# Layer norm, causal attention and top-two mixture of experts with residual

A Trainium2 kernel in Tile, and a series of changes to it. Each change is traced through the code, then its result is given.

A start-up part loads x, layer-normalises each batch into xnT, computes router logits with gate, and looks AHEAD steps into the attention maxima. The main loop runs 160 steps: each weighs score tiles of one group of four heads, takes one chunk of the expert stream from the generator behind extra() except in the seven steps of alone, and advances the generator route by one yield until it ends. Route ranks the tokens per expert, scatters their rows to slots in DRAM and writes expert and weight; routed blocks then load weights by expert index and store into results, which are gathered and added to x_sb. Short-lived PSUM results share the two slots of tag "mi" in mi_ps. Tile derives the semaphores from the accesses to each tile, and manual dependencies make every slots load wait for all the sends.

## The reference

~~~python
import numpy as np
import jax
import jax.numpy as jnp
def _softmax(x, axis=-1):
    return jax.nn.softmax(x, axis=axis)
def _gelu(x):
    return jax.nn.gelu(x, approximate=True)
def _silu(x):
    return jax.nn.silu(x)
def _sigmoid(x):
    return jax.nn.sigmoid(x)
def _layernorm(x, axis=-1, eps=1e-05):
    m = jnp.mean(x, axis=axis, keepdims=True)
    v = jnp.var(x, axis=axis, keepdims=True)
    return (x - m) / jnp.sqrt(v + eps)
def _scatter_add(tgt, idx, src, axis=0):
    return tgt.at[idx].add(src)
def _segment_sum(src, seg, n):
    return jax.ops.segment_sum(src, seg, n)
kernel_name = 'mk_prb_d1_jaxref_r8_bfec6f'
def setup_inputs(seed: int=0):
    np.random.seed(seed)
    _w = jnp.asarray
    def _L0_attn_setup():
        import jax, jax.numpy as jnp
        import numpy as np
        HEAD_NUM = 16
        NEG_BIG = 1000000.0
        key = jax.random.key(seed)
        ks = jax.random.split(key, 5)
        E = 128
        B, S = (1, 512)
        x = jax.random.normal(ks[0], (B, S, E), dtype=jnp.float32)
        W1 = jax.random.normal(ks[1], (E, 3 * E), dtype=jnp.float32) * (1.0 / np.sqrt(E))
        b1 = jax.random.normal(ks[2], (3 * E,), dtype=jnp.float32) * 0.02
        Wp = jax.random.normal(ks[3], (E, E), dtype=jnp.float32) * (1.0 / np.sqrt(E))
        bp = jax.random.normal(ks[4], (E,), dtype=jnp.float32) * 0.02
        return {'x': x, 'W1': W1, 'b1': b1, 'Wp': Wp, 'bp': bp}
    _L0_attn_in = _L0_attn_setup()
    def _L0_ffn_setup():
        import jax, jax.numpy as jnp
        import numpy as np
        TOP_K = 2
        def _ffn(x, gw, uw, dw):
            return jax.nn.silu(x @ gw.T) * (x @ uw.T) @ dw.T
        key = jax.random.key(seed)
        ks = jax.random.split(key, 8)
        w = lambda k, shape: jax.random.normal(k, shape, jnp.float32) * 0.02
        return dict(x=jax.random.normal(ks[0], (4, 256, 128), jnp.float32), gate_w=w(ks[1], (8, 128)), expert_gate=w(ks[2], (8, 352, 128)), expert_up=w(ks[3], (8, 352, 128)), expert_down=w(ks[4], (8, 128, 352)), shared_gate=w(ks[5], (352, 128)), shared_up=w(ks[6], (352, 128)), shared_down=w(ks[7], (128, 352)))
    _L0_ffn_in = _L0_ffn_setup()
    _d = {'L0_attn_x': _L0_attn_in['x'], 'L0_attn_W1': _L0_attn_in['W1'], 'L0_attn_b1': _L0_attn_in['b1'], 'L0_attn_Wp': _L0_attn_in['Wp'], 'L0_attn_bp': _L0_attn_in['bp'], 'L0_ffn_gate_w': _L0_ffn_in['gate_w'], 'L0_ffn_expert_gate': _L0_ffn_in['expert_gate'], 'L0_ffn_expert_up': _L0_ffn_in['expert_up'], 'L0_ffn_expert_down': _L0_ffn_in['expert_down'], 'L0_ffn_shared_gate': _L0_ffn_in['shared_gate'], 'L0_ffn_shared_up': _L0_ffn_in['shared_up'], 'L0_ffn_shared_down': _L0_ffn_in['shared_down']}
    _x0 = _d['L0_attn_x']
    _d['L0_attn_x'] = jax.random.normal(jax.random.fold_in(jax.random.key(seed), 1), (8, 512, 128), dtype=_x0.dtype)
    del _x0
    return _d
def reference(L0_attn_x, L0_attn_W1, L0_attn_b1, L0_attn_Wp, L0_attn_bp, L0_ffn_gate_w, L0_ffn_expert_gate, L0_ffn_expert_up, L0_ffn_expert_down, L0_ffn_shared_gate, L0_ffn_shared_up, L0_ffn_shared_down):
    def _L0_attn_ref(x, W1, b1, Wp, bp):
        import jax, jax.numpy as jnp
        import numpy as np
        HEAD_NUM = 16
        NEG_BIG = 1000000.0
        B, S, E = x.shape
        H = HEAD_NUM
        d = E // H
        dk = jnp.asarray(d, x.dtype) ** 0.5
        h = x @ W1 + b1
        h = jnp.swapaxes(h.reshape(B, S, H, 3 * d), 1, 2)
        q, k, v = (h[..., :d], h[..., d:2 * d], h[..., 2 * d:])
        w = jnp.einsum('bhqd,bhkd->bhqk', q, k) / dk
        mask = jnp.tril(jnp.ones((S, S), dtype=x.dtype))
        w = jax.nn.softmax(w * mask - (1.0 - mask) * NEG_BIG, axis=-1)
        a = jnp.einsum('bhqk,bhkd->bhqd', w, v)
        a = jnp.swapaxes(a, 1, 2).reshape(B, S, E)
        return a @ Wp + bp
    def _L0_ffn_ref(x, gate_w, expert_gate, expert_up, expert_down, shared_gate, shared_up, shared_down):
        import jax, jax.numpy as jnp
        import numpy as np
        TOP_K = 2
        def _ffn(x, gw, uw, dw):
            return jax.nn.silu(x @ gw.T) * (x @ uw.T) @ dw.T
        B, S, H = x.shape
        xf = x.reshape(-1, H)
        T = xf.shape[0]
        E = expert_gate.shape[0]
        shared = _ffn(xf, shared_gate, shared_up, shared_down)
        logits = xf @ gate_w.T
        probs = jax.nn.softmax(logits, axis=-1)
        topw, topi = jax.lax.top_k(probs, TOP_K)
        topw = topw / (topw.sum(-1, keepdims=True) + 1e-20)
        comb = jnp.zeros((T, E), xf.dtype).at[jnp.arange(T)[:, None], topi].add(topw)
        def body(acc, ws):
            gw, uw, dw, wcol = ws
            return (acc + _ffn(xf, gw, uw, dw) * wcol[:, None], None)
        routed, _ = jax.lax.scan(body, jnp.zeros_like(xf), (expert_gate, expert_up, expert_down, comb.T))
        return (shared + routed).reshape(B, S, H)
    x = L0_attn_x
    xn = _layernorm(x, axis=-1)
    x = x + _L0_attn_ref(xn, L0_attn_W1, L0_attn_b1, L0_attn_Wp, L0_attn_bp) + _L0_ffn_ref(xn, L0_ffn_gate_w, L0_ffn_expert_gate, L0_ffn_expert_up, L0_ffn_expert_down, L0_ffn_shared_gate, L0_ffn_shared_up, L0_ffn_shared_down)
    return x
_drawn_inputs = setup_inputs
def setup_inputs(seed=0):
    import zlib
    import numpy as np
    out = dict(_drawn_inputs(seed))
    spreads = {}
    factors = {'L0_attn_b1': 17.328,
     'L0_attn_bp': 15.961,
     'L0_ffn_gate_w': 8.0,
     'L0_ffn_expert_gate': 8.0,
     'L0_ffn_expert_up': 8.0,
     'L0_ffn_expert_down': 8.0,
     'L0_ffn_shared_gate': 5.959,
     'L0_ffn_shared_up': 5.908,
     'L0_ffn_shared_down': 5.937}
    for name, (base, spread) in spreads.items():
        noise = np.random.default_rng([zlib.crc32(name.encode()), seed]).standard_normal(out[name].shape)
        drawn = base * np.exp(spread * noise) if base else spread * noise
        out[name] = jnp.asarray(drawn.astype(out[name].dtype))
    for name, factor in factors.items():
        out[name] = (out[name] * factor).astype(out[name].dtype)
    return out
~~~

## The kernel

This version passes the check below.

~~~python
import struct
from contextlib import ExitStack
from functools import partial
import concourse.bass as bass
import concourse.tile as tile
from concourse import mybir
from concourse.bass import ds, ts
from concourse.masks import make_identity
from concourse._compat import with_exitstack
F32 = mybir.dt.float32
I32 = mybir.dt.int32
BF16 = mybir.dt.bfloat16
AF = mybir.ActivationFunctionType
ALU = mybir.AluOpType
AX = mybir.AxisListType
PSUM = bass.MemoryType.PSUM
PE = mybir.EngineType.PE
SP = mybir.EngineType.SP
DVE = mybir.EngineType.DVE
ACT = mybir.EngineType.Activation
DRAM = bass.MemoryType.DRAM
SYNC = mybir.DependencyInfo(mybir.DependencyClass.Sync, mybir.DependencyReason.DATA)
P = 128
B, S, E = 8, 512, 128
H, D = 16, 8
NC = S // P
NT = B * NC
NG = H // 4
HH = H // 2
NU = 3
NV = 2
AHEAD = 8
EARLY = 9
NE = 8
FF = 352
NF = 3
FP = NF * P
TOPK = 2
NP = TOPK * NT * P
BLK = P
MB = 2
PAIR = MB * BLK
NB = (NP // BLK + NE - 1 + MB - 1) // MB * MB
LAG = 3
EPS = 1e-5
MASKED = -1e30
PAIR_OF_ONES = struct.unpack("<f", b"\x80\x3f\x80\x3f")[0]
QK = 9 * D
@with_exitstack
def attn_moe_kernel(
    ctx: ExitStack,
    tc: tile.TileContext,
    x: bass.AP,
    w1q: bass.AP,
    w1k: bass.AP,
    bq: bass.AP,
    bk: bass.AP,
    w1v: bass.AP,
    bv: bass.AP,
    wp: bass.AP,
    bp: bass.AP,
    gate_w: bass.AP,
    w_exp: bass.AP,
    out: bass.AP,
):
    nc = tc.nc
    const = ctx.enter_context(tc.tile_pool(name="const", bufs=1))
    ctx.enter_context(tc.manual_schedule(engines={PE, DVE, ACT, SP}))
    eps_sb = const.tile([P, 1], F32, name="eps_sb")
    nc.vector.memset(eps_sb, EPS)
    x_sb = const.tile([P, NT, E], F32, name="x_sb")
    w1q_sb = const.tile([E, P], F32, name="w1q_sb")
    w1k_sb = const.tile([E, P], F32, name="w1k_sb")
    bq_sb = const.tile([P, 1], F32, name="bq_sb")
    bk_sb = const.tile([P, 1], F32, name="bk_sb")
    w1v_sb = const.tile([E, H * D], F32, name="w1v_sb")
    bv_sb = const.tile([P, H, D], F32, name="bv_sb")
    gate_sb = const.tile([E, NE], F32, name="gate_sb")
    ws_sb = const.tile([P, 3 * FP], F32, name="ws_sb")
    wp_sb = const.tile([E, E], F32, name="wp_sb")
    bp_sb = const.tile([P, E], F32, name="bp_sb")
    def load_x(b):
        nc.sync.dma_start(x_sb[:, ts(b, NC), :], x[b].rearrange("(c p) e -> p c e", p=P))
    root = const.tile([P, 1], F32, name="root")
    nc.scalar.activation(root, eps_sb, AF.Sqrt)
    load_x(0)
    nc.sync.dma_start(w1q_sb, w1q)
    nc.sync.dma_start(w1k_sb, w1k)
    nc.scalar.dma_start(gate_sb, gate_w)
    nc.scalar.dma_start(bq_sb, bq)
    nc.scalar.dma_start(bk_sb, bk)
    nc.scalar.dma_start(w1v_sb, w1v)
    load_x(1)
    nc.sync.dma_start(bv_sb.rearrange("p h d -> p (h d)"), bv.to_broadcast([P, H * D]))
    for b in range(2, B):
        load_x(b)
    nc.sync.dma_start(ws_sb, w_exp[NE])
    ident = const.tile([P, P], F32, name="ident")
    make_identity(nc, ident)
    v_ext = []
    for i in range(NV):
        t = const.tile([P, NC, H, 32], F32, name=f"v_ext{i}")
        v_ext.append(t)
    qs, ks = [], []
    for i in range(NU):
        q = const.tile([P, HH, S], BF16, name=f"qs{i}")
        k = const.tile([P, HH, S], BF16, name=f"ks{i}")
        qs.append(q)
        ks.append(k)
    nc.gpsimd.memset(ks[0][64:96].rearrange("p h s -> p (h s)").bitcast(F32), PAIR_OF_ONES)
    for t in v_ext:
        nc.gpsimd.memset(t, 0.0)
        nc.gpsimd.memset(t[:, :, :, D : D + 1], 1.0)
    mask_q = const.tile([P, P], BF16, name="mask_q")
    mask_k = const.tile([P, P], BF16, name="mask_k")
    for m, sign in ((mask_q, 1), (mask_k, -1)):
        nc.gpsimd.memset(m, 0.0)
        nc.gpsimd.affine_select(
            out=m, in_=m, pattern=[[-sign, P]], compare_op=ALU.is_ge, fill=MASKED,
            base=0, channel_multiplier=sign,
        )
    ident16 = const.tile([P, P], BF16, name="ident16")
    nc.scalar.copy(ident16, ident)
    ones16 = const.tile([P, P], BF16, name="ones16")
    nc.gpsimd.memset(ones16, 1.0)
    before = const.tile([P, P], BF16, name="before")
    nc.gpsimd.affine_select(
        out=before, in_=ones16, pattern=[[1, P]], compare_op=ALU.is_gt, fill=0.0,
        base=0, channel_multiplier=-1,
    )
    count_i = const.tile([P, NB], I32, name="count_i")
    nc.gpsimd.iota(count_i, pattern=[[1, NB]], base=0, channel_multiplier=0)
    rank = const.tile([P, NE], F32, name="rank")
    for e in range(NE):
        nc.vector.memset(rank[:, e : e + 1], float(NE - e))
    upto = const.tile([P, NE, NE], F32, name="upto")
    nc.gpsimd.memset(upto, 1.0)
    nc.gpsimd.affine_select(
        out=upto, in_=upto, pattern=[[1, NE], [-1, NE]], compare_op=ALU.is_ge, fill=0.0,
        base=0, channel_multiplier=0,
    )
    xnT = const.tile([E, NT * P], F32, name="xnT")
    rows_attT = const.tile([P, NT * P], F32, name="rows_attT")
    rows = rows_attT.rearrange("p (t e) -> p t e", e=E)
    attT = rows_attT
    weight = const.tile([P, TOPK, NT], F32, name="weight")
    slot = const.tile([P, TOPK, NT], I32, name="slot")
    expert = const.tile([P, NB], I32, name="expert")
    dram1 = ctx.enter_context(tc.tile_pool(name="dram1", bufs=1, space=DRAM))
    slots = dram1.tile([NB * BLK, E], F32, name="slots")
    results = dram1.tile([NB * BLK, E], F32, name="results")
    def pool(name, bufs, **kw):
        return ctx.enter_context(tc.tile_pool(name=name, bufs=bufs, **kw))
    dram = pool("scratch", 2, space=DRAM)
    qk = pool("qk", 1)
    at = pool("at", 2)
    pr = pool("prob", 4)
    hid = pool("hid", 2)
    res = pool("res", 3)
    w_ps = pool("w_ps", 1, space=PSUM)
    m_ps = pool("m_ps", 1, space=PSUM)
    av_ps = pool("av_ps", 1, space=PSUM)
    gu_ps = pool("gu_ps", 1, space=PSUM)
    mi_ps = pool("mi_ps", 2, space=PSUM)
    def misc(shape, name, dtype=F32):
        return mi_ps.tile(shape, dtype, tag="mi", name=name)
    a_sb, in_dram, parts_of = {}, {}, {}
    def project_qk(b, i):
        if i == 0:
            p_new = qk.tile([P, 2, 3, S], BF16, name="parts")
            r_new = qk.tile([P, 2, S], F32, name="rest")
            parts_of[b] = p_new, r_new
        parts, rest = parts_of[b]
        w, bias = ((w1q_sb, bq_sb), (w1k_sb, bk_sb))[i]
        ps = misc([P, S], "qk_ps")
        nc.tensor.matmul(ps, lhsT=w, rhs=xnT[:, ts(b, S)], start=True, stop=True)
        nc.scalar.activation(parts[:, i, 0, :], ps, AF.Identity, bias=bias)
        nc.vector.scalar_tensor_tensor(
            rest[:, i, :], ps, bias, parts[:, i, 0, :], ALU.add, ALU.subtract
        )
    def split_qk(b, i):
        parts, rest = parts_of[b]
        nc.scalar.copy(parts[:, i, 1, :], rest[:, i, :])
        nc.vector.tensor_tensor(parts[:, i, 2, :], rest[:, i, :], parts[:, i, 1, :], ALU.subtract)
        if i == 0:
            dq = dram.tile([3, D * H, S], BF16, name="dq")
            nc.sync.dma_start(dq.rearrange("p m s -> m p s"), parts[:, 0])
            in_dram[b] = (dq.rearrange("p (d h) s -> (p d) h s", h=H),)
        else:
            dk = dram.tile([5, D * H, S], BF16, name="dk")
            nc.sync.dma_start(dk[:3].rearrange("p m s -> m p s"), parts[:, 1])
            nc.sync.dma_start(dk[3:].rearrange("p m s -> m p s"), parts[:, 1, :2])
            in_dram[b] += (dk.rearrange("p (d h) s -> (p d) h s", h=H),)
    def project_v(b):
        ps = misc([P, NC, H, D], "v_ps")
        for c in range(NC):
            nc.tensor.matmul(
                ps[:, c].rearrange("p h d -> p (h d)"),
                lhsT=xnT[:, ts(b * NC + c, P)], rhs=w1v_sb, start=True, stop=True,
            )
        nc.vector.tensor_tensor(
            v_ext[b % NV][:, :, :, :D], ps,
            bv_sb.unsqueeze(1).to_broadcast([P, NC, H, D]), ALU.add,
        )
    def fetch(u):
        b, half = divmod(u, 2)
        heads = ds(half * HH, HH)
        rows_q, rows_k = in_dram[b]
        for r in range(3):
            at_ = slice(24 * r, 24 * r + 24)
            nc.sync.dma_start(qs[u % NU][at_], rows_q[:, heads])
            d = nc.sync.dma_start(ks[u % NU][at_], rows_k[8 * r : 8 * r + 24, heads])
        return d.ins
    def scores(out_, n, jj, i, queries):
        u, h = n // 2 % NU, n % 2 * 4 + jj
        q, k = qs[u][:, h, :], ks[u][:, h, :]
        if queries:
            lhsT, rhs = q[:QK, ts(i, P)], k[:QK, : (i + 1) * P]
        else:
            lhsT, rhs = k[: QK + 3, ts(i, P)], q[: QK + 3, i * P :]
        nc.tensor.matmul(out_, lhsT=lhsT, rhs=rhs, start=True, stop=False)
    def masked(out_, m):
        nc.tensor.matmul(out_, lhsT=ident16, rhs=m, start=False, stop=True)
    TILES = [("wide", 0), ("wide", 2), ("mixed", 0), ("mixed", 2), ("half", 0)]
    NTILES = len(TILES)
    def fill(n, kind, j, queries):
        ps = (m_ps if queries else w_ps).tile([P, 2, S], F32, name="sc" if queries else "scT")
        m = mask_q if queries else mask_k
        by_width = {(i + 1) * P if queries else S - i * P: i for i in range(NC)}
        def diagonal(w):
            return w - P if queries else 0
        for t in range(2):
            if kind == "half":
                for u in range(2):
                    scores(ps[:, t, ts(u, 2 * P)], n, 2 * t + u, by_width[2 * P], queries)
                    at_ = u * 2 * P + diagonal(2 * P)
                    masked(ps[:, t, at_ : at_ + P], m)
                continue
            at_ = 0
            for w in (S,) if kind == "wide" else (3 * P, P):
                scores(ps[:, t, at_ : at_ + w], n, j + t, by_width[w], queries)
                d = at_ + diagonal(w)
                masked(ps[:, t, d : d + P], m)
                at_ += w
        return ps
    row_max = {}
    def maxima(n, kind, j):
        ps = fill(n, kind, j, True)
        if (kind, j) == TILES[0]:
            m_new = at.tile([P, 4, NC], F32, name="row_max")
            row_max[n] = m_new
        m = row_max[n]
        if kind == "wide":
            found = [(ps, m[:, j : j + 2, 3])]
        elif kind == "mixed":
            found = [
                (ps[:, :, : 3 * P], m[:, j : j + 2, 2]),
                (ps[:, :, 3 * P :], m[:, j : j + 2, 0]),
            ]
        else:
            found = [(ps.rearrange("p t (u k) -> p (t u) k", u=2), m[:, :, 1])]
        for x_, out_ in found:
            nc.vector.tensor_reduce(out_, x_, AX.X, ALU.max)
    def shift_parts(n):
        m = row_max.pop(n).rearrange("p j c -> p (j c)")
        parts = at.tile([P, 3, 16], BF16, name="m_parts")
        rest = at.tile([P, 16], F32, name="m_rest")
        nc.vector.scalar_tensor_tensor(parts[:, 0], m, -2.0, m, ALU.mult, ALU.add)
        nc.vector.scalar_tensor_tensor(rest, m, -1.0, parts[:, 0], ALU.mult, ALU.subtract)
        nc.vector.scalar_tensor_tensor(parts[:, 1], rest, 2.0, rest, ALU.mult, ALU.subtract)
        nc.vector.tensor_tensor(parts[:, 2], rest, parts[:, 1], ALU.subtract)
        return parts
    def shift(n, parts):
        ps = misc([48, P], "mT_ps", BF16)
        nc.tensor.transpose(ps, parts.rearrange("p r m -> p (r m)"), ident16)
        mT = at.tile([48, P], BF16, name="mT")
        nc.vector.tensor_copy(mT, ps)
        for r in range(3):
            nc.sync.dma_start(
                qs[n // 2 % NU][QK + r : QK + r + 1, ts(n % 2, 4), :].rearrange(
                    "o h (c s) -> o (h c) s", s=P
                ),
                mT[ts(r, 16)],
            )
    def weigh(n, kind, j):
        ps = fill(n, kind, j, False)
        pT = pr.tile([P, 2, S], F32, name="pT")
        nc.scalar.activation(pT, ps, AF.Exp, scale=D**-0.5)
        return pT
    def attend(n, tiles, av):
        b, g = divmod(n, NG)
        def add(jj, c, weights):
            nc.tensor.matmul(
                av[32 * jj : 32 * jj + 32, c * P :], lhsT=v_ext[b % NV][:, c, 4 * g + jj, :],
                rhs=weights, start=(c == 0), stop=(c == NC - 1), skip_group_check=True,
            )
        heads = [(j + t, pT[:, t]) for _, j, pT in reversed(tiles) for t in range(2)]
        kind = tiles[0][0]
        if kind == "wide":
            for jj, w in heads:
                add(jj, 0, w)
        elif kind == "mixed":
            for jj, w in heads:
                add(jj, 1, w[:, : 3 * P])
            for jj, w in heads:
                add(jj, 3, w[:, 3 * P :])
        else:
            for t, w in heads:
                for u in range(2):
                    add(2 * t + u, 2, w[:, ts(u, 2 * P)])
    group_sums = {}
    def evacuate(n, av):
        o_sb = at.tile([P, S], F32, name="o_sb")
        nc.scalar.copy(o_sb, av)
        group_sums[n] = o_sb
    def divide(n):
        b, g = divmod(n, NG)
        o_sb = group_sums.pop(n)
        ot = misc([P, NC, 4, 32], "ot")
        for c in range(NC):
            nc.tensor.transpose(ot[:, c].rearrange("p j s -> p (j s)"), o_sb[:, ts(c, P)], ident)
        rden = at.tile([P, NC, 4, 1], F32, name="rden")
        nc.vector.reciprocal(rden, ot[:, :, :, D : D + 1])
        if g == 0:
            a_new = at.tile([P, NC, E], F32, name="a_new")
            a_sb[b] = a_new
        nc.vector.tensor_tensor(
            a_sb[b][:, :, ts(g, 4 * D)].rearrange("p c (j d) -> p c j d", d=D),
            ot[:, :, :, :D], rden.to_broadcast([P, NC, 4, D]), ALU.mult,
        )
    def turn(b):
        ps = misc([E, S], "aT_ps")
        for c in range(NC):
            nc.tensor.transpose(ps[:, ts(c, P)], a_sb[b][:, c, :], ident)
        nc.scalar.copy(attT[:, ts(b, S)], ps)
    def offset(b):
        xb = x_sb[:, ts(b, NC), :]
        with tc.issue_after(sent[-1]):
            nc.gpsimd.tensor_tensor(xb, xb, bp_sb.unsqueeze(1).to_broadcast([P, NC, E]), ALU.add)
    def join(b):
        ps = misc([P, NC, E], "p_ps")
        for c in range(NC):
            nc.tensor.matmul(
                ps[:, c], lhsT=attT[:, ts(b * NC + c, P)], rhs=wp_sb, start=True, stop=True
            )
        xb = x_sb[:, ts(b, NC), :]
        nc.vector.tensor_tensor(xb, ps, xb, ALU.add)
    stream = [("shared", j) for j in range(EARLY)]
    stream += [("routed", j) for j in range(NB // MB)]
    stream += [("shared", j) for j in range(EARLY, NT // MB)]
    weights, held, turned, hidden = {}, {}, {}, {}
    later_pools = {}
    sent, stored = [], []
    def load_weights(k, c):
        if k >= len(stream) or stream[k][0] == "shared":
            return
        j = MB * stream[k][1] + c
        e = nc.sync.value_load(expert[0:1, j : j + 1], min_val=0, max_val=NE - 1)
        w = later_pools["wexp"].tile([P, 3 * FP], F32, name="w")
        nc.sync.dma_start(w, w_exp[ds(e, 1)].rearrange("o p f -> p (o f)"))
        weights.setdefault(k, []).append(w)
    def load_slots(k):
        if k >= len(stream) or stream[k][0] == "shared":
            return
        j = stream[k][1]
        s = later_pools["inp"].tile([P, MB, E], F32, name="s")
        d = nc.sync.dma_start(s, slots[ts(j, PAIR)].rearrange("(c p) e -> p c e", p=P))
        for i in sent:
            tc.add_manual_dep(d.ins, i.name, SYNC, reason="any pair may be in this block")
        held[k] = s
    def turn_slots(k):
        kind, j = stream[k]
        if kind == "shared":
            turned[k] = [ws_sb], xnT[:, ts(j, PAIR)]
            return
        s = held.pop(k)
        ps = misc([E, PAIR], "s_ps")
        for c in range(MB):
            nc.tensor.transpose(ps[:, ts(c, P)], s[:, c, :], ident)
        sT = later_pools["inp"].tile([E, PAIR], F32, name="sT")
        nc.scalar.copy(sT, ps)
        turned[k] = weights[k], sT
    def chunk(k, f):
        w, sT = turned[k]
        if f == 0:
            h_new = hid.tile([P, NF, PAIR], F32, name="h")
            hidden[k] = h_new
        h = hidden[k]
        gu = gu_ps.tile([P, 2, PAIR], F32, name="gu")
        for i in range(2):
            for c in range(len(w)):
                part = ts(c, PAIR // len(w))
                nc.tensor.matmul(
                    gu[:, i, part], lhsT=w[c][:, ds(i * FP + f * P, P)], rhs=sT[:, part],
                    start=True, stop=True,
                )
        th = res.tile([P, PAIR], F32, name="th")
        nc.scalar.activation(th, gu[:, 0], AF.Tanh, scale=0.5)
        nc.vector.scalar_tensor_tensor(th, th, 1.0, gu[:, 0], ALU.add, ALU.mult)
        nc.vector.tensor_tensor(h[:, f], gu[:, 1], th, ALU.mult)
    def down(k):
        kind, j = stream[k]
        w, _ = turned.pop(k)
        h = hidden.pop(k)
        y = misc([P, MB, E], "y")
        for c in range(MB):
            for f in range(NF):
                nc.tensor.matmul(
                    y[:, c], lhsT=h[:, f, ts(c, P)],
                    rhs=w[c % len(w)][:, ds(2 * FP + f * P, P)],
                    start=(f == 0), stop=(f == NF - 1),
                )
        if kind == "routed":
            o = res.tile([P, MB, E], F32, name="o")
            nc.scalar.copy(o, y)
            nc.scalar.dma_start(results[ts(j, PAIR)].rearrange("(c p) e -> p c e", p=P), o)
            stored.append(j)
            return
        xb = x_sb[:, ts(j, MB), :]
        nc.vector.scalar_tensor_tensor(xb, y, 0.5, xb, ALU.mult, ALU.add)
    def experts():
        turn_slots(0)
        for k in range(len(stream)):
            yield partial(chunk, k, 0), [partial(down, k - 1)] if k else []
            for c in range(MB):
                load_weights(k + 2, c)
            if k + 1 == EARLY:
                load_slots(k + 1)
            if k >= EARLY:
                load_slots(k + 2)
            yield partial(chunk, k, 1), [partial(turn_slots, k + 1)] if k + 1 < len(stream) else []
            if k + 1 == EARLY:
                load_slots(k + 2)
            yield partial(chunk, k, 2), []
        yield None, [partial(down, len(stream) - 1)]
    def send(i, t):
        d = nc.gpsimd.indirect_dma_start(
            slots, bass.IndirectOffsetOnAxis(ap=slot[:, i, t : t + 1], axis=0), rows[:, t, :], None,
        )
        if sent:
            tc.declare_no_dep(d.ins, group="sends", reason="no two pairs share a slot")
        tc.add_to_no_dep_group("sends", d.ins)
        sent.append(d.ins)
    got = {}
    def collect(t, i):
        r = later_pools["got"].tile([P, E], F32, name="r")
        nc.gpsimd.indirect_dma_start(
            r, None, results, bass.IndirectOffsetOnAxis(ap=slot[:, i, t : t + 1], axis=0)
        )
        got[t, i] = r
    def add_up(t, i):
        nc.vector.scalar_tensor_tensor(
            x_sb[:, t, :], got.pop((t, i)), weight[:, i, t : t + 1], x_sb[:, t, :],
            ALU.mult, ALU.add,
        )
    beside = experts()
    aside = []
    late = []
    total_steps = B * NG * NTILES
    ready = {}
    def due(step, f):
        ready.setdefault(step, []).append(f)
    def look(t):
        n, i = divmod(t, NTILES)
        maxima(n, *TILES[i])
        if i == NTILES - 1:
            parts = shift_parts(n)
            due(t - AHEAD + 1, partial(shift, n, parts))
    def side(step, most):
        for f in ready.pop(step, []):
            f()
        for _ in range(most):
            if aside:
                aside.pop(0)()
    def extra():
        do, more = next(beside, (None, []))
        if do is not None:
            do()
        aside.extend(more)
    early = ExitStack()
    ro = early.enter_context(tc.tile_pool(name="router", bufs=1))
    ln = early.enter_context(tc.tile_pool(name="ln", bufs=3))
    count = ro.tile([P, NB], F32, name="count")
    nc.gpsimd.tensor_copy(count, count_i)
    logits = ro.tile([P, NT, NE], F32, name="logits")
    zeros = ro.tile([P, 1, E], F32, name="zeros")
    nc.gpsimd.memset(zeros, 0.0)
    none = ro.tile([P, NT, NE], BF16, name="none")
    nc.vector.memset(none, 0.0)
    mv = ro.tile([P, NT, 2], F32, name="mv")
    rstd = ro.tile([P, NT], F32, name="rstd")
    less = ro.tile([P, NT], F32, name="less")
    def clear(behind):
        step = 12
        for at_ in range(0, NB, step):
            d = nc.gpsimd.dma_start(
                slots[at_ * P : (at_ + step) * P].rearrange("(c p) e -> p c e", p=P),
                zeros.to_broadcast([P, step, E]),
            )
            tc.add_manual_dep(d.ins, behind.name, SYNC, reason="the queues are theirs till then")
    def measure(t0, t1):
        for t in range(t0, t1):
            stats = ln.tile([P, 6], F32, name="stats")
            nc.vector.bn_stats(stats, x_sb[:, t, :])
            nc.vector.bn_aggr(mv[:, t, :], stats)
    def scale(b0, b1):
        these = slice(b0 * NC, b1 * NC)
        std = ln.tile([P, (b1 - b0) * NC], F32, name=f"std{b0}", bufs=1)
        nc.scalar.activation(std, mv[:, these, 1], AF.Sqrt, bias=eps_sb)
        nc.vector.reciprocal(rstd[:, these], std)
        nc.vector.scalar_tensor_tensor(
            less[:, these], mv[:, these, 0], -1.0, rstd[:, these], ALU.mult, ALU.mult
        )
    def norm(b):
        tp = misc([E, S], "tp")
        for c in range(NC):
            t = b * NC + c
            if c % 2:
                nc.scalar.activation(
                    rows[:, t, :], x_sb[:, t, :], AF.Identity,
                    bias=less[:, t : t + 1], scale=rstd[:, t : t + 1],
                )
            else:
                nc.vector.scalar_tensor_tensor(
                    rows[:, t, :], x_sb[:, t, :], rstd[:, t : t + 1],
                    less[:, t : t + 1].to_broadcast([P, E]), ALU.mult, ALU.add,
                )
            nc.tensor.transpose(tp[:, ts(c, P)], rows[:, t, :], ident)
        nc.scalar.copy(xnT[:, ts(b, S)], tp)
    def gate(b):
        lg = misc([P, NC, NE], "lg")
        for c in range(NC):
            nc.tensor.matmul(
                lg[:, c, :], lhsT=xnT[:, ts(b * NC + c, P)], rhs=gate_sb, start=True, stop=True
            )
        nc.scalar.copy(logits[:, ts(b, NC), :], lg)
    def spread(v):
        return v.unsqueeze(2).to_broadcast([P, NT, NE])
    def route():
        rank_b = rank.unsqueeze(1).to_broadcast([P, NT, NE])
        lmax = ro.tile([P, NT], F32, name="lmax")
        nc.vector.tensor_reduce(lmax, logits, AX.X, ALU.max)
        left = logits
        hots, tops = [], [lmax]
        for i in range(TOPK):
            if i:
                rest = ro.tile([P, NT, NE], F32, name="rest")
                nc.vector.scalar_tensor_tensor(rest, hots[0], MASKED, logits, ALU.mult, ALU.add)
                left = rest
                top = ro.tile([P, NT], F32, name=f"top{i}")
                nc.vector.tensor_reduce(top, left, AX.X, ALU.max)
                tops.append(top)
                yield
            cand = ro.tile([P, NT, NE], F32, name=f"cand{i}")
            nc.vector.tensor_tensor(cand, left, spread(tops[i]), ALU.is_equal)
            nc.vector.tensor_tensor(cand, cand, rank_b, ALU.mult)
            if not i:
                yield
            first = ro.tile([P, NT], F32, name=f"first{i}")
            nc.vector.tensor_reduce(first, cand, AX.X, ALU.max)
            hot = ro.tile([P, NT, NE], F32, name=f"hot{i}")
            nc.vector.tensor_tensor(hot, cand, spread(first), ALU.is_equal)
            hots.append(hot)
        both = ro.tile([P, NT, NE], BF16, name="both")
        nc.vector.tensor_tensor(both, hots[0], hots[1], ALU.add)
        yield
        mine = ro.tile([P, NE], F32, name="mine")
        nc.vector.tensor_reduce(mine, both.rearrange("p t e -> p e t"), AX.X, ALU.add)
        mine16 = ro.tile([P, NE], BF16, name="mine16")
        nc.vector.tensor_copy(mine16, mine)
        place = misc([P, NT, NE], "place")
        nc.tensor.matmul(place, lhsT=before, rhs=none, start=True, stop=False)
        for t in range(NT - 1):
            nc.tensor.matmul(
                place[:, t + 1 :], lhsT=ones16,
                rhs=both[:, t : t + 1].to_broadcast([P, NT - 1 - t, NE]),
                start=False, stop=False, skip_group_check=True,
            )
        nc.tensor.matmul(place, lhsT=before, rhs=both, start=False, stop=True)
        total_ps = misc([P, NE], "total_ps")
        nc.tensor.matmul(total_ps, lhsT=ones16, rhs=mine16, start=True, stop=True)
        total = ro.tile([P, NE], F32, name="total")
        nc.vector.tensor_copy(total, total_ps)
        most = NT * P // BLK
        full_at = ro.tile([P, most], F32, name="full_at")
        nc.vector.tensor_scalar_mul(full_at, count[:, :most], float(BLK))
        over = ro.tile([P, NE, most], F32, name="over")
        nc.vector.tensor_tensor(
            over, total.unsqueeze(2).to_broadcast([P, NE, most]),
            full_at.unsqueeze(1).to_broadcast([P, NE, most]), ALU.is_gt,
        )
        blocks = ro.tile([P, NE], F32, name="blocks")
        nc.vector.tensor_reduce(blocks, over, AX.X, ALU.add)
        sums = ro.tile([P, NE, NE], F32, name="sums")
        nc.vector.tensor_tensor(
            sums, upto, blocks.unsqueeze(1).to_broadcast([P, NE, NE]), ALU.mult
        )
        ends = ro.tile([P, NE], F32, name="ends")
        nc.vector.tensor_reduce(ends, sums, AX.X, ALU.add)
        starts = ro.tile([P, NE], F32, name="starts")
        nc.vector.tensor_tensor(starts, ends, blocks, ALU.subtract)
        where = ro.tile([P, NT, NE], F32, name="where")
        nc.vector.scalar_tensor_tensor(
            where, starts.unsqueeze(1).to_broadcast([P, NT, NE]), float(BLK), place,
            ALU.mult, ALU.add,
        )
        yield
        for i in range(TOPK):
            own = ro.tile([P, NT, NE], F32, name=f"own{i}")
            nc.vector.tensor_tensor(own, where, hots[i], ALU.mult)
            own_sum = ro.tile([P, NT], F32, name=f"own_sum{i}")
            nc.vector.tensor_reduce(own_sum, own, AX.X, ALU.add)
            nc.vector.tensor_copy(slot[:, i], own_sum)
        for i in range(TOPK):
            for t in range(NT):
                send(i, t)
        yield
        done = ro.tile([P, NB, NE], F32, name="done")
        nc.vector.tensor_tensor(
            done, count.unsqueeze(2).to_broadcast([P, NB, NE]),
            ends.unsqueeze(1).to_broadcast([P, NB, NE]), ALU.is_ge,
        )
        which = ro.tile([P, NB], F32, name="which")
        nc.vector.tensor_reduce(which, done, AX.X, ALU.add)
        nc.vector.tensor_scalar_min(expert, which, float(NE - 1))
        yield
        prob = ro.tile([P, NT, NE], F32, name="prob")
        nc.vector.tensor_tensor(prob, logits, spread(lmax), ALU.subtract)
        nc.scalar.activation(prob, prob, AF.Exp)
        psum = ro.tile([P, NT], F32, name="psum")
        nc.vector.tensor_reduce(psum, prob, AX.X, ALU.add)
        nc.vector.reciprocal(psum, psum)
        chosen = []
        for i in range(TOPK):
            p_ = ro.tile([P, NT], F32, name=f"p{i}")
            nc.vector.tensor_tensor(p_, tops[i], lmax, ALU.subtract)
            nc.scalar.activation(p_, p_, AF.Exp)
            nc.vector.tensor_tensor(p_, p_, psum, ALU.mult)
            chosen.append(p_)
        wsum = ro.tile([P, NT], F32, name="wsum")
        nc.vector.scalar_tensor_tensor(
            wsum, chosen[0], 1e-20, chosen[1], ALU.add, ALU.add
        )
        nc.vector.reciprocal(wsum, wsum)
        for i in range(TOPK):
            nc.vector.scalar_tensor_tensor(
                weight[:, i], chosen[i], 0.5, wsum, ALU.mult, ALU.mult
            )
    routing = route()
    done_routing = []
    def some_routing():
        if not done_routing and next(routing, "end") == "end":
            done_routing.append(True)
            early.close()
            later_pools["wexp"] = pool("wexp", 3 * MB)
            later_pools["inp"] = pool("inp", 3)
            later_pools["got"] = pool("got", 10)
    measure(0, NC)
    scale(0, 1)
    norm(0)
    measure(NC, 3 * NC)
    project_qk(0, 0)
    measure(3 * NC, 3 * NC + 2)
    split_qk(0, 0)
    project_qk(0, 1)
    measure(3 * NC + 2, 4 * NC)
    split_qk(0, 1)
    behind = fetch(0)
    scale(1, 4)
    for i in range(1, NU):
        nc.sync.dma_start(ks[i][QK : QK + 3], ks[0][QK : QK + 3])
    fetch(1)
    clear(behind)
    project_v(0)
    gate(0)
    norm(1)
    measure(4 * NC, NT)
    scale(4, B)
    gate(1)
    norm(2)
    gate(2)
    nc.sync.dma_start(wp_sb, wp)
    nc.sync.dma_start(bp_sb, bp.to_broadcast([P, E]))
    whole = 3
    gathers = [(t, i) for t in range(NT) for i in range(TOPK)]
    spare = total_steps + whole - NF * len(stream)
    alone = {total_steps - 2 - 2 * i for i in range(spare)}
    for t in range(AHEAD):
        look(t)
        if t < AHEAD - whole:
            norm(t + 3)
            gate(t + 3)
        else:
            extra()
            some_routing()
        side(t - AHEAD, 1)
    for n in range(B * NG):
        b, g = divmod(n, NG)
        waiting = []
        if g == 0 and b + 1 < B:
            due(5 * n + 3, partial(project_qk, b + 1, 0))
            due(5 * n + 4, partial(split_qk, b + 1, 0))
            due(5 * n + 4, partial(project_qk, b + 1, 1))
            due(5 * n + 5, partial(split_qk, b + 1, 1))
            due(5 * n + 5, partial(project_v, b + 1))
        if g == 2:
            due(5 * n + 2, partial(offset, b))
        for i, (kind, j) in enumerate(TILES):
            step = n * NTILES + i
            if i == 3 and n % 2 == 1 and (n + 3) // 2 < 2 * B:
                fetch((n + 3) // 2)
            waiting.append((kind, j, weigh(n, kind, j)))
            if step not in alone:
                extra()
            if step + AHEAD < total_steps:
                look(step + AHEAD)
            some_routing()
            for f in late:
                f()
            late = []
            if i == 1:
                av = av_ps.tile([P, S], F32, name="av")
            if i in (1, 3, 4):
                late = [partial(attend, n, waiting, av)]
                waiting = []
            side(step, 1)
            if len(stored) == NB // MB:
                for _ in range(2 + step % 2):
                    if gathers:
                        collect(*gathers[0])
                        due(step + LAG, partial(add_up, *gathers.pop(0)))
        late.append(partial(evacuate, n, av))
        due(step + 2, partial(divide, n))
        if g == NG - 1:
            due(step + 3, partial(turn, b))
            due(step + 4, partial(join, b))
    for f in late:
        f()
    while aside or beside is not None:
        do, more = next(beside, (None, []))
        if do is None and not more and not aside:
            break
        if do is not None:
            do()
        aside.extend(more)
        while aside:
            aside.pop(0)()
    for step in sorted(ready):
        for f in ready[step]:
            f()
    while gathers:
        collect(*gathers[0])
        add_up(*gathers.pop(0))
    for b in range(B):
        nc.sync.dma_start(out[b].rearrange("(c p) e -> p c e", p=P), x_sb[:, ts(b, NC), :])
_OUT = (B, S, E)
def _lay_out(inp):
    import numpy as np
    a = {k: np.asarray(v) for k, v in inp.items()}
    w1 = a["L0_attn_W1"].reshape(E, H, 3 * D)
    b1 = a["L0_attn_b1"].reshape(H, 3 * D)
    def by_dim(v):
        return np.swapaxes(v, -1, -2).reshape(*v.shape[:-2], D * H)
    def experts(name):
        return np.concatenate([a[f"L0_ffn_expert_{name}"], a[f"L0_ffn_shared_{name}"][None]], axis=0)
    pad = ((0, 0), (0, 0), (0, FP - FF))
    w_gate = np.pad(experts("gate").transpose(0, 2, 1), pad)
    w_up = np.pad(experts("up").transpose(0, 2, 1), pad)
    w_down = np.pad(experts("down"), pad)
    w_down = w_down.reshape(NE + 1, E, NF, P).transpose(0, 3, 2, 1).reshape(NE + 1, P, FP)
    arrays = {
        "x": a["L0_attn_x"],
        "w1q": by_dim(w1[:, :, :D]),
        "w1k": by_dim(w1[:, :, D : 2 * D]),
        "bq": by_dim(b1[:, :D]).reshape(P, 1),
        "bk": by_dim(b1[:, D : 2 * D]).reshape(P, 1),
        "w1v": w1[:, :, 2 * D :].reshape(E, H * D),
        "bv": b1[:, 2 * D :].reshape(1, H * D),
        "wp": a["L0_attn_Wp"],
        "bp": a["L0_attn_bp"].reshape(1, E),
        "gate_w": a["L0_ffn_gate_w"].T,
        "w_exp": np.concatenate([w_gate, w_up, w_down], axis=2),
    }
    return {f"in_{k}_dram": np.ascontiguousarray(v) for k, v in arrays.items()}
def kernel(**inputs):
    import concourse.bacc as bacc
    from concourse.bass_utils import run_bass_kernel_spmd
    nc = bacc.Bacc("TRN2", target_bir_lowering=False, num_devices=1)
    arrays = _lay_out(inputs)
    args = [
        nc.dram_tensor(k, v.shape, mybir.dt.from_np(v.dtype), kind="ExternalInput").ap()
        for k, v in arrays.items()
    ]
    args.append(nc.dram_tensor("out_0_dram", _OUT, F32, kind="ExternalOutput").ap())
    with tile.TileContext(nc) as tc:
        attn_moe_kernel(tc, *args)
    r = run_bass_kernel_spmd(nc, [arrays], core_ids=[0])
    return r.results[0]["out_0_dram"]
~~~

## The check

Each version is built for the chip and then run in the instruction-level simulator with its race detector on. The run must end, and the outputs must be finite and agree with the reference within bounds. A version can fail by a data race (a PSUM bank conflict among them), a semaphore race, a deadlock, NaN or inf, wrong values, a read of memory that it has not written, or a refusal by the build. The simulator fills memory that was never written with NaN and refuses most reads of bytes that still belong to an earlier tile. Tile gives a tile its slot at its first write; tiles of one tag take their slots in the order in which the code first writes them, while other ready work may be reordered; a deadlock over slots is found when the kernel is built.

## Change 1, to the kernel above

~~~diff
--- before.py
+++ after.py
@@ -30,7 +30,7 @@
 NU = 3
 NV = 2
 AHEAD = 8
-EARLY = 9
+EARLY = 10
 NE = 8
 FF = 352
 NF = 3
@@ -568,7 +568,8 @@
         nc.vector.tensor_reduce(mine, both.rearrange("p t e -> p e t"), AX.X, ALU.add)
         mine16 = ro.tile([P, NE], BF16, name="mine16")
         nc.vector.tensor_copy(mine16, mine)
-        place = misc([P, NT, NE], "place")
+        sums_ps = misc([P, NT + 1, NE], "place")
+        place, total_ps = sums_ps[:, :NT], sums_ps[:, NT]
         nc.tensor.matmul(place, lhsT=before, rhs=none, start=True, stop=False)
         for t in range(NT - 1):
             nc.tensor.matmul(
@@ -577,8 +578,8 @@
                 start=False, stop=False, skip_group_check=True,
             )
         nc.tensor.matmul(place, lhsT=before, rhs=both, start=False, stop=True)
-        total_ps = misc([P, NE], "total_ps")
         nc.tensor.matmul(total_ps, lhsT=ones16, rhs=mine16, start=True, stop=True)
+        yield
         total = ro.tile([P, NE], F32, name="total")
         nc.vector.tensor_copy(total, total_ps)
         most = NT * P // BLK
@@ -672,13 +673,12 @@
     fetch(1)
     clear(behind)
     project_v(0)
+    norm(1)
     gate(0)
-    norm(1)
     measure(4 * NC, NT)
     scale(4, B)
+    norm(2)
     gate(1)
-    norm(2)
-    gate(2)
     nc.sync.dma_start(wp_sb, wp)
     nc.sync.dma_start(bp_sb, bp.to_broadcast([P, E]))
     whole = 3
@@ -686,11 +686,12 @@
     spare = total_steps + whole - NF * len(stream)
     alone = {total_steps - 2 - 2 * i for i in range(spare)}
     for t in range(AHEAD):
-        look(t)
         if t < AHEAD - whole:
             norm(t + 3)
-            gate(t + 3)
-        else:
+        look(t)
+        if t <= AHEAD - whole:
+            gate(t + 2)
+        if t >= AHEAD - whole:
             extra()
             some_routing()
         side(t - AHEAD, 1)
~~~

This change raises EARLY to ten, puts place and total_ps into one PSUM tile with a yield before total_ps is read, and reorders the norm, gate and look calls of the start-up. Two things are to be checked: whether the sums in place survive the start=True matmul into total_ps and the yield until where is computed, and whether gate fills every batch of logits before route reads it.

`sums_ps = misc([P, NT + 1, NE], "place")` holds 33 × 8 fp32 values, 1056 bytes per partition, inside one 2 KiB bank. All 33 matmuls into `place` are issued before the `start=True` matmul into the eight columns of `total_ps`. The Trainium skill's PSUM page states that matmuls complete in program order and that such a start clears the bank's has_written bits, not its data. No later matmul adds to `place`, so its sums stay.

The fourth `some_routing` call, at step 0, stops at the new `yield`; the fifth is at step 1. Between them `side(0, 1)` pops `down(0)`, whose `y` is the only other `misc` tile and takes the second slot. `sums_ps` keeps its own until `where` has read it.

`gate(0)` and `gate(1)` precede the loop, and `gate(t + 2)` covers batches 2 to 7 for t = 0 to 5. Each batch's `norm` ran earlier. `gate(7)` precedes the first `some_routing` at t = 5, so all 32 rows of `logits` are written.

Verdict: it passes the check.

Result: the version passed the check.

## Change 2, on top of change 1

~~~diff
--- before.py
+++ after.py
@@ -30,7 +30,7 @@
 NU = 3
 NV = 2
 AHEAD = 8
-EARLY = 10
+EARLY = 9
 NE = 8
 FF = 352
 NF = 3
~~~

This change sets EARLY back from ten to nine, so the routed blocks enter the stream one shared block sooner, while route keeps its additional yield. Two things are to be checked: whether route has written expert, issued every send and let later_pools be opened before load_weights and load_slots first need them, and whether each shared block, before or after the routed ones, is still processed exactly once.

`route` has seven yields here, so its eighth `next` ends it. `some_routing` runs at t = 5, 6, 7 and then once per step from step 0. The sixth call, step 2, issues the 64 sends; the seventh, step 3, writes `expert`; the eighth, step 4, opens `later_pools`.

Up to step 145 `extra` runs at the same places, so call m, counted from 0, falls at step m − 3. `load_weights(k + 2, c)` first meets a routed entry at k = 7, in call 3·7 + 1 = 22, step 19. `load_slots(k + 1)` follows at k = 8, call 25, step 22, with all 64 entries in `sent`. Both come after step 4.

`stream` holds shared blocks from `range(EARLY)`, 0 to 8, then 36 routed pairs, then shared blocks from `range(EARLY, NT // MB)`, 9 to 15. That is 52 entries, with each of the 16 shared blocks once. `experts` yields three chunks and one `down` per entry, so each shared pair of rows in `x_sb` gets one addition from `down`.

Verdict: it passes the check.

Result: the version passed the check.

## Change 3, to the kernel above

~~~diff
--- before.py
+++ after.py
@@ -686,11 +686,12 @@
     spare = total_steps + whole - NF * len(stream)
     alone = {total_steps - 2 - 2 * i for i in range(spare)}
     for t in range(AHEAD):
-        look(t)
         if t < AHEAD - whole:
             norm(t + 3)
-            gate(t + 3)
-        else:
+        look(t)
+        if t <= AHEAD - whole:
+            gate(t + 2)
+        if t >= AHEAD - whole:
             extra()
             some_routing()
         side(t - AHEAD, 1)
~~~

This change moves norm ahead of look in the start-up loop and runs gate(t + 2) after look for the first six values of t, leaving the calls before the loop alone. Two things are to be checked: whether the gate calls before and inside the loop leave logits complete and correct when some_routing first runs, and whether each gate reads columns of xnT that an earlier norm has written.

Before the loop the code calls `gate(0)`, `gate(1)` and `gate(2)`. Inside, `if t <= AHEAD - whole:` admits t = 0 to 5, so `gate(t + 2)` runs for batches 2 to 7. Batch 2 is computed twice: each call takes its own `lg` tile, fills it with `start=True` matmuls from the same `xnT` columns and `gate_sb`, and copies it to the same rows of `logits`. The second copy writes equal values.

The eight batches give 8 × 4 = 32 rows, all of `logits`. `some_routing` is first called at t = 5, below `gate(7)` in the same pass, so `route` reads a complete tile.

`norm(0)`, `norm(1)` and `norm(2)` precede the loop. At t = 0 `gate(2)` reads the columns of `norm(2)`. For t = 1 to 5, `gate(t + 2)` reads batch t + 2, which `norm` wrote in the pass before. `scale(4, B)` precedes the loop, so `rstd` and `less` are ready for batches 4 to 7. `look` touches neither `xnT` nor `logits`, so its new place after `norm` changes no value.

Verdict: it passes the check.

Result: the version passed the check.

## Change 4, on top of change 1

~~~diff
--- before.py
+++ after.py
@@ -578,8 +578,8 @@
                 start=False, stop=False, skip_group_check=True,
             )
         nc.tensor.matmul(place, lhsT=before, rhs=both, start=False, stop=True)
+        total_ps = misc([P, NE], "total_ps")
         nc.tensor.matmul(total_ps, lhsT=ones16, rhs=mine16, start=True, stop=True)
-        yield
         total = ro.tile([P, NE], F32, name="total")
         nc.vector.tensor_copy(total, total_ps)
         most = NT * P // BLK
~~~

This change gives total_ps its own misc tile again and removes the yield between its matmul and the copy into total, while place remains a view of sums_ps. Two things are to be checked: whether the two slots of mi_ps let sums_ps and total_ps be live together until their readers have run, and whether route, one step shorter, still delivers slot and expert before their readers.

`total_ps = misc([P, NE], "total_ps")` follows the last matmul into `place`, so `sums_ps` and `total_ps` occupy both slots of `mi_ps`. With the `yield` gone, the copy into `total` and the operation writing `where` stand in the same fourth call of `route`, at step 0. `y` of `down(0)` is requested only afterwards, by `side(0, 1)`. The two reads depend on matmuls issued before them and on no later `misc` tile, so the slots are freed and `y` gets one.

`place` is fully written by its `start=True` matmul, and `total_ps` by its own in another bank.

`route` now has six yields. Call five, step 1, writes `slot` and then issues the sends that read it; call six, step 2, writes `expert`; call seven, step 3, opens `later_pools`. With `EARLY = 10`, `load_weights(10, c)` comes in `extra` call 25, counted from 0, step 22, and `load_slots(10)` in call 28, step 25. `collect` waits until 36 pairs are in `stored`. Every reader therefore follows its writer.

Verdict: it passes the check.

Result: the version passed the check.

## Change 5, on top of change 1

~~~diff
--- before.py
+++ after.py
@@ -686,12 +686,11 @@
     spare = total_steps + whole - NF * len(stream)
     alone = {total_steps - 2 - 2 * i for i in range(spare)}
     for t in range(AHEAD):
+        look(t)
         if t < AHEAD - whole:
             norm(t + 3)
-        look(t)
-        if t <= AHEAD - whole:
-            gate(t + 2)
-        if t >= AHEAD - whole:
+            gate(t + 3)
+        else:
             extra()
             some_routing()
         side(t - AHEAD, 1)
~~~

This change restores the start-up loop that calls look first, then norm(t + 3) and gate(t + 3), and otherwise extra and some_routing, while the calls before the loop stay as they are. Two things are to be checked: whether each norm writes its columns of xnT before a gate or a shared block reads them, and whether the gate calls together write all of logits before route reads it.

`norm(0)`, `norm(1)` and `norm(2)` run before the loop, and `norm(t + 3)` writes batches 3 to 7 for t = 0 to 4. In each of those passes `gate(t + 3)` follows the `norm` of its own batch. The first shared block's chunk comes from `extra()` at t = 5, after every `norm`. All columns of `xnT` are therefore written before they are read.

The gate calls are another matter. Before the loop stand only `gate(0)` and `gate(1)`. The loop's `gate(t + 3)` for t = 0 to 4 gives batches 3, 4, 5, 6 and 7. That is seven calls, and none of them is for batch 2.

Each call writes four of the 32 rows of `logits`, so rows 8 to 11, 32 of 256 values per partition, have no writer; no memset covers the tile either. At t = 5 the first `some_routing` executes `nc.vector.tensor_reduce(lmax, logits, AX.X, ALU.max)`, which reads all 32 rows. It meets the unwritten four, so the tokens of batch 2 would be routed by values that no instruction wrote.

Verdict: it reads memory that it has not written, or goes out of bounds.

Result: the version read memory that it had not written, or went out of bounds.

~~~text
RuntimeError: Attempt to read data for sbuf tensor logits_188 (id: 42) accessed memory that's partially uninitialized
~~~
